# A change to a kernel

A Trainium2 kernel in raw Bass for eight cores. Each change is traced through the code before it is run; then its result is given, and at the end why.

## The inputs

The reference program's inputs, by name, type and shape, before any split over the cores:

~~~text
L0_attn_x: float32 [8, 512, 128]
L0_attn_Wq: float32 [128, 128]
L0_attn_bq: float32 [128]
L0_attn_Wk: float32 [128, 128]
L0_attn_bk: float32 [128]
L0_attn_Wv: float32 [128, 128]
L0_attn_bv: float32 [128]
L0_attn_Wo: float32 [128, 128]
L0_attn_bo: float32 [128]
L0_ffn_g1: float32 [128]
L0_ffn_be1: float32 [128]
L0_ffn_mix_w: float32 [128, 128]
L0_ffn_mix_b: float32 [128]
L0_ffn_g2: float32 [128]
L0_ffn_be2: float32 [128]
L0_ffn_router_w: float32 [128, 8]
L0_ffn_w1: float32 [8, 128, 512]
L0_ffn_b1: float32 [8, 512]
L0_ffn_w2: float32 [8, 512, 128]
L0_ffn_b2: float32 [8, 128]
L0_c: float32 [8, 128]
L0_wmod: float32 [128, 768]
L1_attn_phase: float32 [4, 128]
L1_attn_Wq: float32 [128, 512]
L1_attn_bq: float32 [512]
L1_attn_Wk: float32 [128, 512]
L1_attn_bk: float32 [512]
L1_attn_Wv: float32 [128, 512]
L1_attn_bv: float32 [512]
L1_attn_Wo: float32 [512, 128]
L1_attn_bo: float32 [128]
L1_ffn_Wqkv: float32 [6, 128, 3072]
L1_ffn_q_scale: float32 [6, 64]
L1_ffn_k_scale: float32 [6, 64]
L1_ffn_Wo: float32 [6, 1024, 128]
L1_ffn_ln_g: float32 [6, 128]
L1_ffn_ln_b: float32 [6, 128]
L1_ffn_W1: float32 [6, 128, 682]
L1_ffn_b1: float32 [6, 682]
L1_ffn_W2: float32 [6, 341, 128]
L1_ffn_b2: float32 [6, 128]
L1_c: float32 [8, 128]
L1_wmod: float32 [128, 768]
~~~

## The kernel

This version passes the check below. Parts that the changes do not touch are left out, as marked.

~~~python
from contextlib import ExitStack
import numpy as np
import concourse.bass as bass
from concourse import mybir
F32 = mybir.dt.float32
BF16 = mybir.dt.bfloat16
ACT = mybir.ActivationFunctionType
ALU = mybir.AluOpType
AX_X = mybir.AxisListType.X
CORES = 8
B, T, D = 1, 512, 128
P = 128
# ... lines 13 to 16 left out
BANK = 512
# ... lines 18 to 20 left out
H1, HD1, TB = 4, 128, 32
DEPTH, H2, HD2, WIN = 6, 16, 64, 32
INNER = H2 * HD2
# ... lines 24 to 78 left out
        self.nc, self.ctx, self.uses = nc, ctx, {}
# ... lines 80 to 82 left out
    def sb(self, ctx, name, shape, dt=F32):
        return ctx.enter_context(self.nc.sbuf_tensor(self.fresh(name), shape, dt))
    def ps(self, ctx, name, shape, dt=F32):
# ... lines 86 to 88 left out
class Norm:
    def __init__(self, core, ctx, source, target, scale, shift, bank=None):
        self.S, self.source, self.target, self.scale, self.shift = core, source, target, scale, shift
        self.before = core.normed
# ... lines 93 to 115 left out
    def apply(self, dve, i):
        dve.wait_ge(self.S.norm_sems["rstd"], self.count(i))
        dve.tensor_tensor(self.work[:, i, :], self.centered_ps[:, i, :], self.work[:, i, :],
                          ALU.mult).then_inc(self.S.norm_sems["scaled"], 1)
        dve.wait_ge(self.S.norm_sems["scaled"], self.count(i))
        to = self.target(i)
        for r, ap in to if isinstance(to, list) else [(slice(0, P), to)]:
            ins = dve.tensor_scalar(ap, self.work[r, i, :], self.scale[r, :], self.shift[r, :], ALU.mult, ALU.add)
# ... lines 124 to 128 left out
def prelude(core, A, C):
    nc, S = core.nc, core
    x_loaded, square_loaded, cond_loaded, weights_loaded, rest_loaded = (
        core.sem(n) for n in ("x_loaded", "square_loaded", "cond_loaded", "weights_loaded", "rest_loaded"))
    S.wmod_loaded = [core.sem(f"wmod{l}_loaded") for l in range(2)]
    turned, taken, silu_ready, mod_done, w_turned = (
        core.sem(n) for n in ("x_turned", "x_taken", "silu_ready", "mod_done", "w_turned"))
    with ExitStack() as ctx:
# ... lines 137 to 146 left out
        with nc.Block() as block:
# ... lines 148 to 164 left out
            def _(pe):
# ... lines 166 to 178 left out
                for j in range(2):
                    mm = modulation(core, pe, pm[:, j:j + 1], 0, j)
                mm.then_inc(mod_done, 1)
# ... lines 182 to 221 left out
def finish_modulation(core, dve):
    S, raw = core, core.mod_raw
# ... lines 224 to 233 left out
    for j in (2, 5):
        sign, size = S.gate_sign[:, :], S.gate_size[:, :]
        ordered(dve.tensor_scalar(sign, raw[:, :, j], 0.0, 2.0, ALU.is_ge, ALU.mult))
        ordered(dve.tensor_scalar(sign, sign, 1.0, None, ALU.subtract))
        ordered(dve.scalar_tensor_tensor(out=size, in0=raw[:, :, j], scalar=-1.0, in1=raw[:, :, j], op0=ALU.mult, op1=ALU.max))
        ordered(dve.tensor_scalar(size, size, 0.25, None, ALU.max))
        ordered(dve.tensor_tensor(S.mod[:, :, j, 0], sign, size, ALU.mult))
def attention0(core, loads, load_mask):
    nc, S = core.nc, core
    names = ("projected rope_step rotated parts_step v_done v_ready spilled_q spilled_k score_done max_ready part_step "
             "mod_done mod_taken maxt_done rows_taken rows_ready gated st_done exp_done pv_done o_ready ot_done onorm_step of_done of_ready "
# ... lines 245 to 248 left out
    GH = 4
    NG = H0 // GH
# ... lines 251 to 256 left out
    RING, MAXB = 5, 3
# ... lines 258 to 262 left out
    with ExitStack() as ctx:
# ... lines 264 to 271 left out
        mx = core.sb(ctx, "a0_max", [P, NG, TT, GH])
# ... lines 273 to 277 left out
        on = tb[:, 0, :].rearrange("p (c m) -> p c m", c=TT)
        of, os_, mb = ta[:, 0, :], qk, parts[0:NP * GH, 0, 0:2, :]
        ring = core.ps(ctx, "a0_ring", [P, RING, BANK])
# ... lines 281 to 298 left out
        with nc.Block() as block:
# ... lines 300 to 308 left out
            def _(sp):
# ... lines 310 to 315 left out
                for g in range(NG):
# ... lines 317 to 322 left out
            def _(pe):
                def project(i):
                    pe.matmul(ring[:, i, :], S.w0[:, (0, 4, 1, 5)[i], :], S.h[:, 0, :], start=True,
                              stop=True).then_inc(sm["projected"], 1)
                def values():
                    for c in range(TT):
                        mm = pe.matmul(t1[:, P * c:P * c + P], S.h[:, 0, P * c:P * c + P], S.w0[:, 2, :], start=True, stop=True)
                    mm.then_inc(sm["v_done"], 1)
# ... lines 331 to 342 left out
                def turn_out(g):
# ... lines 344 to 346 left out
                    pe.wait_ge(sm["rows_taken"], min(g + 2, NG))
# ... lines 348 to 350 left out
                def turn_normed():
                    pe.wait_ge(sm["onorm_step"], 2 * NG)
                    pe.wait_ge(sm["rows_taken"], NG)
# ... lines 354 to 359 left out
                def largest(n):
# ... lines 361 to 365 left out
                    pe.matmul(ring[:, n % MAXB, :], qs[0:KR, 0, n // TT, P * (n % TT):P * (n % TT) + P],
                              qs[0:KR, 1, n // TT, :], start=True, stop=True).then_inc(sm["score_done"], 1)
                def scores(n):
# ... lines 369 to 374 left out
                    if before:
                        pe.wait_ge(sm["exp_done"], before[-1] + 1)
                    elif n >= NS - LAG:
                        pe.wait_ge(sm["max_ready"], NS)
                    pe.matmul(ring[:, score_bank[n], :], qs[0:KM, 1, GH * g + j, P * c:P * c + P], qs[0:KM, 0, GH * g + j, :],
                              start=True, stop=True).then_inc(sm["st_done"], 1)
                def weighted(q):
# ... lines 382 to 388 left out
                    for n in range(QB * q, QB * q + QB):
                        j = n % GH
                        pe.wait_ge(sm["exp_done"], n + 1)
# ... lines 392 to 396 left out
                for l in range(2):
                    pe.wait_ge(S.wmod_loaded[l], 16)
                    for j in range(2 if l == 0 else 0, 6):
                        mm = modulation(core, pe, og[:, 1, 6 * l + j:6 * l + j + 1], l, j)
                mm.then_inc(sm["mod_done"], 1)
                pe.wait_ge(sm["rope_step"], 4)
                for step in range(NS + LAG):
# ... lines 404 to 412 left out
                    if step >= GS and step % GS == 2 and step // GS <= NG:
                        turn_maxima(step // GS - 1)
                weighted(NS // QB - 1)
                turn_out(NG - 1)
# ... lines 417 to 419 left out
            def _(act):
                def exp(n):
# ... lines 422 to 424 left out
                    act.activation(pt[:, n % NPT, :], ring[:, score_bank[n], :], ACT.Exp, scale=float(HD0) ** -0.5).then_inc(sm["exp_done"], 1)
# ... lines 426 to 438 left out
                for step in range(GS, NS + LAG):
                    if step % GS == 2 and step // GS <= NG:
# ... lines 441 to 446 left out
                copy_out(NG - 1)
# ... lines 448 to 450 left out
            def _(dve):
                def rope(i):
                    table, to = ((S.cos0, ta), (S.sin0, tb))[i % 2]
                    at = 2 * (i % 2) + i // 2
                    dve.wait_ge(sm["projected"], i + 1)
                    dve.scalar_tensor_tensor(out=to[:, i // 2, :], in0=ring[:, i, :], scalar=S.bq[:, at:at + 1], in1=table[:, :],
                                             op0=ALU.add, op1=ALU.mult).then_inc(sm["rope_step"], 1)
# ... lines 458 to 477 left out
                def maximum(n):
                    h, c = n // TT, n % TT
                    dve.wait_ge(sm["score_done"], n + 1)
                    dve.tensor_reduce(mx[:, h // GH, c, h % GH:h % GH + 1], ring[:, n % MAXB, :], AX_X, ALU.max,
# ... lines 482 to 499 left out
                def normalize(g):
# ... lines 501 to 505 left out
                    dve.tensor_tensor(o, t[:, :, :, 0:HD0], rc[:, :, :].unsqueeze(3).broadcast_to([P, TT, GH, HD0]),
                                      ALU.mult).then_inc(sm["onorm_step"], 1)
# ... lines 508 to 519 left out
                dve.tensor_tensor(gated_bias[:, :], S.bo0[:, :], S.mod[:, 0, 2, :], ALU.mult).then_inc(sm["gated"], 1)
# ... lines 521 to 530 left out
                normalize(NG - 1)
                dve.wait_ge(sm["y_done"], 1)
                dve.wait_ge(sm["gated"], 2)
                dve.scalar_tensor_tensor(out=S.xr[:, 0, :], in0=t1[:, :], scalar=S.mod[:, 0, 2, 0:1], in1=S.xr[:, 0, :],
                                         op0=ALU.mult, op1=ALU.add)
def norms_and_mix(core, gb, gains, mix_w, mix_b, mix_loaded):
    nc, S = core.nc, core
# ... lines 538 to 587 left out
def experts_stage(core, attention, later_loads, cast, rw, b1, b2, low, loaded, w1, w2):
    nc, S = core.nc, core
    FC = F0 // P
# ... lines 591 to 593 left out
    with ExitStack() as ctx:
# ... lines 595 to 607 left out
        py = core.ps(ctx, "ex_py", [P, 2, BANK])
# ... lines 609 to 611 left out
        LOGITS = NB1 + NB2
        with nc.Block() as block:
# ... lines 614 to 617 left out
            def _(pe):
# ... lines 619 to 637 left out
                def down(e):
                    if e >= 2:
                        pe.wait_ge(sm["y_ready"], e - 1)
                    for f in range(FC):
                        n = e * FC + f
                        pe.wait_ge(sm["h_ready"], n + 1)
                        mm = pe.matmul(py[:, e % 2, :], w2[:, e, f, :], hs[:, n % (2 * FC), :], start=(f == 0), stop=(f == FC - 1))
                    mm.then_inc(sm["y_done"], 1)
# ... lines 646 to 648 left out
                for c in range(TT):
                    mm = pe.matmul(pl[:, LOGITS + E0 * c:LOGITS + E0 * c + E0], S.n[:, 0, P * c:P * c + P], rw[:, :], start=True,
                                   stop=True)
                mm.then_inc(sm["logits"], 1)
# ... lines 653 to 699 left out
            def _(dve):
# ... lines 701 to 721 left out
                ordered(dve.tensor_tensor(pr[:, :, :], pr[:, :, :], wide(total), ALU.mult))
# ... lines 723 to 725 left out
                ordered(dve.tensor_tensor(eq[:, :, :], eq[:, :, :], low[:, :].unsqueeze(1).broadcast_to([P, TT, E0 * E0]),
                                          ALU.mult))
# ... lines 728 to 730 left out
                ordered(dve.tensor_tensor(pr[:, :, :], pr[:, :, :], rank[:, :, :], ALU.mult))
# ... lines 732 to 742 left out
                for e in range(E0):
# ... lines 744 to 748 left out
                    if e == E0 - 1:
                        dve.wait_ge(sm["acc_ready"], E0 - 1)
                        dve.scalar_tensor_tensor(out=S.xr[:, 0, :], in0=acc[:, :], scalar=S.mod[:, 0, 5, 0:1], in1=S.xr[:, 0, :],
                                                 op0=ALU.mult, op1=ALU.add).then_inc(sm["summed"], 1)
                        dve.wait_ge(sm["y_done"], E0)
                    dve.scalar_tensor_tensor(out=ys[:, e % 2, :], in0=py[:, e % 2, :], scalar=b2t[:, e:e + 1], in1=cs[:, e % 2, :],
                                             op0=ALU.add, op1=ALU.mult).then_inc(sm["y_ready"], 1)
                dve.wait_ge(sm["y_ready"], E0)
                dve.wait_ge(sm["summed"], 1)
                dve.scalar_tensor_tensor(out=S.xr[:, 0, :], in0=ys[:, (E0 - 1) % 2, :], scalar=S.mod[:, 0, 5, 0:1], in1=S.xr[:, 0, :],
                                         op0=ALU.mult, op1=ALU.add)
def ffn0(core, A, C, attention, layers):
    nc, S = core.nc, core
# ... lines 762 to 769 left out
        S.experts_loaded, gains, cast = core.sem("experts_loaded"), core.sem("gains_loaded"), core.sem("pick_loaded")
        def loads(sp):
            for i, n in enumerate(("g1", "be1", "g2", "be2")):
                sp.dma_start(gb[:, i:i + 1], column(A["L0_ffn_" + n])).then_inc(gains, 16)
            sp.dma_start(mix_w[:, :], A["L0_ffn_mix_w"]).then_inc(mix_loaded, 16)
            sp.dma_start(mix_b[:, :], column(A["L0_ffn_mix_b"])).then_inc(mix_loaded, 16)
            sp.dma_start(rw[:, :], A["L0_ffn_router_w"]).then_inc(router_loaded, 16)
            sp.dma_start(b1[:, :], A["L0_ffn_b1"].rearrange("e (c p) -> (e c) p", p=P)).then_inc(router_loaded, 16)
            sp.dma_start(b2[:, :], A["L0_ffn_b2"]).then_inc(router_loaded, 16)
            sp.dma_start(low[:, :], C["lower"]).then_inc(router_loaded, 16)
            sp.dma_start(w1[:, :, :], A["L0_ffn_w1"].rearrange("e d f -> d e f")).then_inc(S.experts_loaded, 16)
            sp.dma_start(w2[:, :, :, :], A["L0_ffn_w2"].rearrange("e (c p) d -> p e c d", p=P)).then_inc(S.experts_loaded, 16)
        def later_loads(sp):
            attention.load(sp, A)
            layers.load_first(sp, A, C)
        def load_small(pool):
            pool.dma_start(S.pick[:, :, :].rearrange("p h m -> p (h m)"), C["pick"]).then_inc(cast, 16)
            pool.dma_start(S.identb[:, :], C["ident"]).then_inc(cast, 16)
            attention.load_small(pool, A, C)
            layers.load_mask(pool, C)
        attention0(core, loads, load_small)
        norms_and_mix(core, gb, gains, mix_w, mix_b, mix_loaded)
        experts_stage(core, attention, later_loads, cast, rw, b1, b2, low, router_loaded, w1, w2)
class Attention1:
    def __init__(self, core, ctx):
        self.core = core
        sb = lambda name, shape, dt=F32: core.sb(ctx, "a1_" + name, shape, dt)
        self.wq, self.wk, self.wv = (sb("w" + n, [P, H1 * HD1]) for n in "qkv")
        self.wo, self.bqk, self.bo, self.bv = sb("wo", [P, H1, P]), sb("bqk", [P, 2, H1]), sb("bo", [P, 1]), sb("bv", [P, HD1])
        self.mask, self.mask4 = sb("mask", [P, P], BF16), sb("mask4", [P, 4, P], BF16)
        self.phase, self.rounded = sb("phase", [P, H1]), sb("round", [P, 2, H1])
        self.reduced, self.trig, self.tbias = sb("reduced", [P, 2, H1]), sb("trig", [P, 2, H1]), sb("tbias", [P, 2, H1])
        self.loaded, self.small_loaded = core.sem("a1_loaded"), core.sem("a1_small_loaded")
        self.trig_step, self.sin_done, self.mask_ready = (core.sem("a1_" + n) for n in ("trig_step", "sin_done", "mask_ready"))
    LOADS, SMALL_LOADS = 16 * 9, 16 * 4
    def load(self, sp, A):
        for n, ap in (("L1_attn_Wq", self.wq), ("L1_attn_Wk", self.wk), ("L1_attn_Wv", self.wv)):
            sp.dma_start(ap[:, :], A[n]).then_inc(self.loaded, 16)
        sp.dma_start(self.wo[:, :, :], A["L1_attn_Wo"].rearrange("(h d) o -> d h o", d=HD1)).then_inc(self.loaded, 16)
        sp.dma_start(self.bo[:, :], column(A["L1_attn_bo"])).then_inc(self.loaded, 16)
        for g in range(H1):
            sp.dma_start(self.bv[TB * g:TB * g + TB, :],
                         A["L1_attn_bv"][HD1 * g:HD1 * g + HD1].partition_broadcast(TB)).then_inc(self.loaded, 16)
    def load_small(self, pool, A, C):
        pool.dma_start(self.mask[:, :], C["mask1"]).then_inc(self.small_loaded, 16)
        with self.core.nc.allow_non_contiguous_dma("small vectors turned onto the partitions"):
            pool.dma_start(self.bqk[:, 0, :], A["L1_attn_bq"].rearrange("(h d) -> d h", d=HD1)).then_inc(self.small_loaded, 16)
            pool.dma_start(self.bqk[:, 1, :], A["L1_attn_bk"].rearrange("(h d) -> d h", d=HD1)).then_inc(self.small_loaded, 16)
            pool.dma_start(self.phase[:, :], A["L1_attn_phase"].rearrange("h d -> d h")).then_inc(self.small_loaded, 16)
    REDUCTIONS = 13
    def reduce_phase(self, dve):
        TWO_PI = 2 * np.pi
        TP_HI = float(np.float32(6.28125))
        TP_LO = float(TWO_PI - 6.28125)
        MAGIC = 1.5 * 2.0 ** 23
        ph, rnd, red = self.phase, self.rounded, self.reduced
        n = 0
        def ordered(ins):
            nonlocal n
            n += 1
            ins.then_inc(self.trig_step, 1)
            dve.wait_ge(self.trig_step, n)
        dve.wait_ge(self.small_loaded, self.SMALL_LOADS)
        for part in range(2):
            ordered(dve.tensor_scalar(rnd[:, part, :], ph[:, :], 1.0 / TWO_PI, 0.25 if part == 0 else 0.0,
                                      ALU.mult, ALU.add))
            ordered(dve.tensor_scalar(rnd[:, part, :], rnd[:, part, :], MAGIC, None, ALU.add))
            ordered(dve.tensor_scalar(rnd[:, part, :], rnd[:, part, :], MAGIC, None, ALU.subtract))
            ordered(dve.scalar_tensor_tensor(out=red[:, part, :], in0=rnd[:, part, :], scalar=-TP_HI, in1=ph[:, :],
                                             op0=ALU.mult, op1=ALU.add))
            ordered(dve.scalar_tensor_tensor(out=red[:, part, :], in0=rnd[:, part, :], scalar=-TP_LO,
                                             in1=red[:, part, :], op0=ALU.mult, op1=ALU.add))
            if part == 0:
                ordered(dve.tensor_scalar(red[:, part, :], red[:, part, :], float(np.pi / 2), None, ALU.add))
            ordered(dve.tensor_scalar(red[:, part, :], red[:, part, :], 3.1415925, -3.1415925, ALU.min, ALU.max))
        dve.tensor_copy(self.mask4[:, :, :], self.mask[:, :].unsqueeze(1).broadcast_to([P, 4, P])).then_inc(self.mask_ready, 1)
    def sine(self, act):
        act.wait_ge(self.trig_step, self.REDUCTIONS)
        act.activation(self.trig[:, :, :], self.reduced[:, :, :], ACT.Sin).then_inc(self.sin_done, 1)
    def run(self):
        nc, S, me = self.core.nc, self.core, self
# ... lines 851 to 857 stand in the diff
        ROWS = GB * TB // H1
        SCALE = float(HD1) ** -0.5
# ... lines 860 to 866 stand in the diff
            gated_bias = S.sb(ctx, "a1_gated_bias", [P, 1])
            ring = S.ps(ctx, "a1_ring", [P, 4, BANK])
            ps = S.ps(ctx, "a1_s", [P, 2, BANK])
            po = S.ps(ctx, "a1_po", [P, BANK])
# ... lines 871 to 883 stand in the diff
                        normalize(pool, g)
                @block.tensor
                def _(pe):
                    def project(h, k):
                        if h >= 2:
                            pe.wait_ge(sem["keys_ready" if k else "queries_ready"], PARTS * (h - 1))
                        w = me.wk if k else me.wq
                        pe.matmul(ring[:, 2 * k + h % 2, :], w[:, HD1 * h:HD1 * h + HD1], S.h[:, 0, :], start=True,
                                  stop=True).then_inc(sem["projected"], 1)
                    def values(g):
                        if g >= 2:
                            pe.wait_ge(sem["values_ready"], g - 1)
                        for i in range(GB):
                            t0 = TB * (GB * g + i)
                            for h in range(H1):
                                mm = pe.matmul(ring[TB * h:TB * h + TB, g % 2, P * i:P * i + P], S.h[:, 0, t0:t0 + TB],
                                               me.wv[:, HD1 * h:HD1 * h + HD1], start=True, stop=True)
                        mm.then_inc(sem["values_done"], 1)
                    def scores(g):
                        if g >= 2:
                            pe.wait_ge(sem["centered"], g - 1)
                        if g == 0:
                            pe.wait_ge(me.mask_ready, 1)
                            pe.wait_ge(sem["queries_ready"], PARTS * H1)
                            pe.wait_ge(sem["keys_ready"], PARTS * H1)
                        pe.matmul(ps[:, g % 2, :], S.identb[:, :], me.mask4[:, :, :].rearrange("p n m -> p (n m)"), start=True,
                                  stop=False, skip_group_check=True)
                        for i in range(GB):
                            for part in range(PARTS):
                                mm = pe.matmul(ps[:, g % 2, P * i:P * i + P],
                                               qp[:, part, GB * g + i, :, :].rearrange("p h t -> p (h t)"),
                                               kp[:, part, GB * g + i, :, :].rearrange("p h t -> p (h t)"),
# ... lines 916 to 922 stand in the diff
                            tr = pe.transpose(ring[:, 2 + g % 2, P * i:P * i + P], pn[:, g % 2, i, :], S.ident[:, :])
                        tr.then_inc(sem["weights_turned"], 1)
# ... lines 925 to 934 stand in the diff
                        to = py[:, ROWS * H1 * g:ROWS * H1 * (g + 1)] if g < NG - 1 else ps[:, 0, 0:ROWS * H1]
                        for j in range(H1):
                            mm = pe.matmul(to, me.wo[:, j, :], ot[:, j, :, ROWS * g:ROWS * (g + 1)], start=(j == 0),
                                           stop=(j == H1 - 1), skip_group_check=True)
                        mm.then_inc(sem["out_done"], 1)
                    for i in range(HALVES):
                        norm.center(pe, i)
                    for i in range(HALVES):
                        norm.mean(pe, i)
                    pe.wait_ge(me.loaded, me.LOADS)
                    for i in range(HALVES):
                        norm.applied(pe, i)
                    for h in range(H1):
                        for k in range(2):
                            project(h, k)
                    pe.wait_ge(sem["queries_ready"], PARTS * (H1 - 1))
                    values(0)
                    for s in range(NG + 2):
                        if s < NG:
                            scores(s)
                            if s:
# ... lines 956 to 967 stand in the diff
                    def queries(h):
                        act.wait_ge(sem["projected"], 2 * h + 1)
                        for part in range(PARTS):
                            act.activation(qp[:, part, :, h, :], ring[:, h % 2, :].rearrange("p (n t) -> p n t", t=TB),
                                           ACT.Identity, bias=tbias[:, part, h:h + 1],
                                           scale=trig[:, part, h:h + 1]).then_inc(sem["queries_ready"], 1)
                    def exp(g):
                        act.wait_ge(sem["centered"], g + 1)
                        act.activation(pr[:, g % 2, :, :], pr[:, g % 2, :, :], ACT.Exp, scale=SCALE).then_inc(sem["exp_done"], 1)
                    def take_turned(g):
                        act.wait_ge(sem["weights_turned"], g + 1)
                        if g >= 2:
                            act.wait_ge(sem["weighed"], g - 1)
                        act.activation(at[:, g % 2, :, :].rearrange("p n (j q) -> p n j q", j=H1),
                                       ring[:, 2 + g % 2, :].rearrange("p (n q j) -> p n j q", n=GB, j=H1), ACT.Identity).then_inc(sem["turned_ready"], 1)
                    for i in range(HALVES):
                        norm.square(act, i)
                    for i in range(HALVES):
                        norm.rstd(act, i)
                    act.wait_ge(sem["bias_turned"], PARTS)
                    for h in range(H1):
                        queries(h)
                    for s in range(NG + 1):
                        if s < NG:
                            exp(s)
                        if s:
                            take_turned(s - 1)
                @block.vector
                def _(dve):
                    def keys(h):
                        dve.wait_ge(sem["projected"], 2 * h + 2)
                        for part in range(PARTS):
                            dve.tensor_scalar(kp[:, part, :, h, :], ring[:, 2 + h % 2, :].rearrange("p (n t) -> p n t", t=TB),
                                              bqk[:, 1, h:h + 1], trig[:, part, h:h + 1], ALU.add,
                                              ALU.mult).then_inc(sem["keys_ready"], 1)
                    def center(g):
                        scores = ps[:, g % 2, :].rearrange("p (n m) -> p n m", m=P)
                        dve.wait_ge(sem["scored"], g + 1)
                        dve.tensor_reduce(mx[:, g % 2, :], scores, AX_X, ALU.max).then_inc(sem["maxima_ready"], 1)
                        dve.wait_ge(sem["maxima_ready"], g + 1)
                        if g >= 2:
                            dve.wait_ge(sem["weights_ready"], g - 1)
                        dve.tensor_tensor(pr[:, g % 2, :, :], scores, mx[:, g % 2, :].unsqueeze(2).broadcast_to([P, GB, P]),
# ... lines 1011 to 1019 stand in the diff
                        dve.tensor_reduce(su[:, g % 2, :], pr[:, g % 2, :, :], AX_X, ALU.add).then_inc(sem["totals_ready"], 1)
                        dve.wait_ge(sem["totals_ready"], g + 1)
                        dve.reciprocal(rs[:, g % 2, :], su[:, g % 2, :]).then_inc(sem["rtotals_ready"], 1)
# ... lines 1023 to 1029 stand in the diff
                    dve.wait_ge(me.sin_done, 1)
                    for part in range(PARTS):
                        dve.tensor_tensor(tbias[:, part, :], trig[:, part, :], bqk[:, 0, :], ALU.mult).then_inc(sem["bias_turned"], 1)
                    dve.tensor_tensor(gated_bias[:, :], me.bo[:, :], S.mod[:, 1, 2, :], ALU.mult).then_inc(sem["bias_gated"], 1)
                    dve.wait_ge(sem["bias_gated"], 1)
                    dve.tensor_scalar(S.xr[:, 0, :], S.xr[:, 0, :], gated_bias[:, 0:1], None, ALU.add).then_inc(sem["stream_biased"], 1)
                    for h in range(H1):
                        keys(h)
                    for s in range(NG + 2):
# ... lines 1039 to 1050 stand in the diff
                        y = py[:, ROWS * H1 * g:ROWS * H1 * (g + 1)] if g < NG - 1 else ps[:, 0, 0:ROWS * H1]
                        x = S.xr[:, 0, :].rearrange("p (h g r) -> p g h r", h=H1, g=NG)[:, g, :, :]
                        dve.scalar_tensor_tensor(out=x, in0=y.rearrange("p (h r) -> p h r", h=H1),
                                                 scalar=S.mod[:, 1, 2, 0:1], in1=x, op0=ALU.mult, op1=ALU.add)
NPAIR = H2 // 2
NW = P // WIN
HALF = P // 2
TILES = DEPTH * TT
PAIRS = TILES // 2
PAIR = 2 * P
FFC = 3
FF_ROWS = [P, P, DI - 2 * P]
KEYS = [3 * WIN, P]
def half_shifted(x, t0, n):
    return x[:, t0:t0 + n]
def in_place(x, t0, n):
    return [(slice(0, HALF), x[0:HALF, t0:t0 + n]), (slice(HALF, P), x[HALF:P, t0 + 1:t0 + n + 1])]
class LocalLayers:
    def __init__(self, core, ctx):
        self.core = core
        sb = lambda name, shape, dt=F32: core.sb(ctx, "la_" + name, shape, dt)
        self.wqkv, self.wo = sb("wqkv", [P, 2, 3 * INNER]), sb("wo", [P, 2, NPAIR, P])
        self.qks = sb("qks", [P, 2, 2, HD2])
        self.w1, self.w2 = sb("w1", [P, 2, 2 * DI]), sb("w2", [P, 2, FFC, P])
        self.b1, self.b2, self.lnp = sb("b1", [P, 2, 2 * FFC]), sb("b2", [P, 2]), sb("ln", [P, 2, 2])
        self.rope = sb("rope", [P, 2, TT, 2, HD2])
        self.mask = sb("mask", [P, 2, 2 * WIN], BF16)
        self.weights_a = [core.sem(f"la_attention_weights{i}") for i in range(2)]
        self.weights_f = [core.sem(f"la_feedforward_weights{i}") for i in range(2)]
        self.loaded, self.mask_loaded = core.sem("la_tables_loaded"), core.sem("la_mask_loaded")
    LOADS_A, LOADS_F = 3 * 16, 11 * 16
    def load_attention(self, sp, A, l):
        done, w = self.weights_a[l % 2], l % 2
        sp.dma_start(self.wqkv[:, w, :], A["L1_ffn_Wqkv"][l]).then_inc(done, 16)
        sp.dma_start(self.qks[:, w, 0, :], A["L1_ffn_q_scale"][l].partition_broadcast(P)).then_inc(done, 16)
        sp.dma_start(self.qks[:, w, 1, :], A["L1_ffn_k_scale"][l].partition_broadcast(P)).then_inc(done, 16)
    def load_feedforward(self, sp, A, l):
        done, w = self.weights_f[l % 2], l % 2
        last = FF_ROWS[FFC - 1]
        sp.dma_start(self.wo[:, w, :, :], A["L1_ffn_Wo"][l].rearrange("(a p) d -> p a d", p=P)).then_inc(done, 16)
        sp.dma_start(self.w1[:, w, :], A["L1_ffn_W1"][l]).then_inc(done, 16)
        sp.dma_start(self.w2[:, w, 0:2, :], A["L1_ffn_W2"][l][0:2 * P, :].rearrange("(a p) d -> p a d", p=P)).then_inc(done, 16)
        sp.dma_start(self.w2[0:last, w, 2, :], A["L1_ffn_W2"][l][2 * P:DI, :]).then_inc(done, 16)
        with self.core.nc.allow_non_contiguous_dma("small vectors turned onto the partitions"):
            for c in range(2):
                sp.dma_start(self.b1[:, w, FFC * c:FFC * c + 2],
                             A["L1_ffn_b1"][l][DI * c:DI * c + 2 * P].rearrange("(a p) -> p a", p=P)).then_inc(done, 16)
                sp.dma_start(self.b1[0:last, w, FFC * c + 2:FFC * c + 3],
                             column(A["L1_ffn_b1"][l][DI * c + 2 * P:DI * c + DI])).then_inc(done, 16)
            for ap, n in ((self.b2[:, w:w + 1], "b2"), (self.lnp[:, w, 0:1], "ln_g"), (self.lnp[:, w, 1:2], "ln_b")):
                sp.dma_start(ap, column(A["L1_ffn_" + n][l])).then_inc(done, 16)
    def load_first(self, sp, A, C):
        for i, n in enumerate(("cos2", "sin2")):
            sp.dma_start(self.rope[:, i, :, :, :].rearrange("p t k d -> p (t k d)"), C[n]).then_inc(self.loaded, 16)
        for l in range(2):
            self.load_attention(sp, A, l)
            self.load_feedforward(sp, A, l)
    def load_mask(self, pool, C):
        pool.dma_start(self.mask[:, :, :].rearrange("p n m -> p (n m)"), C["mask2"]).then_inc(self.mask_loaded, 16)
    @staticmethod
    def bank_uses():
        place, counts = {}, {}
        for k in range(SLOTS):
            for name, stage, *rest in TENSOR_SLOT:
                if 0 <= k - stage < PAIRS and name != "ff_mean":
                    *which, bank = rest
                    use = (name, 2 * (k - stage) + which[0], *which[1:]) if name in TILE_STEPS else (name, k - stage, *which)
                    key = (name in WIDE_USES, bank)
                    counts[key] = counts.get(key, 0) + 1
                    place[use] = (bank, counts[key])
        return place
    def run(self, A, result):
        nc, S, me = self.core.nc, self.core, self
        sem = {n: S.sem("la_" + n) for n in (
            "zeroed weights_zeroed tables_ready projected squared raw_sums sums_ready ln_step norms_ready rotated rotated_last "
            "scaled turned scored maxima_ready centered exp_ready totals_ready rtotals_ready weights_ready "
            "weights_turned weighed out_done v_done ff_centered ff_squared ff_var ff_ln ff_rstd ff_scaled ff_normed "
            "ff_up ff_gelu ff_down floor_set stream_done out_turned out_taken out_stored").split()}
        moved = [S.sem(f"la_bank{i}_moved_out") for i in range(4)]
        wide_moved = [S.sem(f"la_wide_bank{i}_moved_out") for i in range(2)]
# ... lines 1131 to 1133 left out
        with ExitStack() as ctx:
# ... lines 1135 to 1168 left out
            with nc.Block() as block:
                @block.tensor
                def _(pe):
# ... lines 1172 to 1181 left out
                    def project(n, m, _):
# ... lines 1183 to 1194 left out
                        for half in range(2):
                            at = INNER * m + BANK * half
                            mm = pe.matmul(to[:, half, :], x, me.wqkv[:, w, at:at + BANK], start=True, stop=True)
                        mm.then_inc(sem["projected"], 1)
                    def values(n, _):
                        to = wide_bank("values", n)
                        x = half_shifted(xs(n // TT), P * (n % TT), P)
                        for half in range(2):
                            at = 2 * INNER + BANK * half
                            mm = pe.matmul(to[:, half, :], x, me.wqkv[:, layer_of(n) % 2, at:at + BANK],
                                           start=True, stop=True)
                        mm.then_inc(sem["v_done"], 1)
                    def turn(n, m, g, _):
                        to = bank("turn", n, m, g)
                        pe.wait_ge(sem["scaled"], 2 * n + m + 1)
                        for j in range(4):
                            at = g * BANK + P * j
                            tr = pe.transpose(to[:, P * j:P * j + P], qkn[:, m, at:at + P], S.ident[:, :])
                        tr.then_inc(sem["turned"], 1)
                    def score(n, u, _):
# ... lines 1215 to 1219 left out
                        for p in range(NPAIR):
                            for w in (2 * u, 2 * u + 1):
                                r, at = HALF * (w % 2), P * i + WIN * w
                                mm = pe.matmul(to[r:r + HALF, HALF * p:HALF * p + HALF], qb[:, n % 2, p, w, :],
                                               kt[:, p, at:at + 2 * WIN], start=True, stop=True, skip_group_check=True)
                        mm.then_inc(sem["scored"], 1)
                    def turn_weights(n, u, v, _):
                        to, keys = bank("turn_weights", n, u, v), KEYS[u]
                        pe.wait_ge(sem["weights_ready"], 2 * n + u + 1)
                        for j in range(NPAIR // 2):
                            tr = pe.transpose(to[0:keys, P * j:P * j + P], pn[:, (2 * n + u) % 4, NPAIR // 2 * v + j, 0:keys], S.ident[:, :])
                        tr.then_inc(sem["weights_turned"], 1)
                    def weigh(n, u, _):
# ... lines 1233 to 1238 left out
                        for p in range(NPAIR):
# ... lines 1240 to 1242 left out
                            for h in range(2):
                                at = P * p + HD2 * h
                                values = vp[0:keys, n % 2, at:at + HD2] if u == 0 else vn[0:keys, n % 4, at:at + HD2]
                                weights = pt[0:keys, u, p, :].rearrange("k (w h t) -> k w h t", w=2, h=2)[:, :, h, :]
                                mm = pe.matmul(to[HD2 * h:HD2 * h + HD2, HALF * p:HALF * p + HALF], values, weights, start=True,
                                               stop=True, skip_group_check=True)
                        mm.then_inc(sem["weighed"], 1)
                    def out(n, _):
                        to = bank("out", n)
                        if n % TT == 0:
                            pe.wait_ge(me.weights_f[layer_of(n) % 2], me.LOADS_F * (layer_of(n) // 2 + 1))
                        for u in range(2):
                            j, count = place[("weigh", n, u)]
                            pe.wait_ge(moved[j], count)
                        for p in range(NPAIR):
                            mm = pe.matmul(to[:, 0:P], me.wo[:, layer_of(n) % 2, p, :], os_[:, n % 2, p, :], start=(p == 0),
                                           stop=(p == NPAIR - 1))
                        mm.then_inc(sem["out_done"], 1)
# ... lines 1261 to 1280 left out
                    def ff_down(b, _):
                        to = bank("ff_down", b)
                        for c, rows in enumerate(FF_ROWS):
                            j, count = place[("ff_up", b, c)]
                            pe.wait_ge(moved[j], count)
                            mm = pe.matmul(to[:, 0:PAIR], me.w2[0:rows, b // 2 % 2, c, :], fs[0:rows, c, :], start=(c == 0),
                                           stop=(c == FFC - 1))
                        mm.then_inc(sem["ff_down"], 1)
# ... lines 1289 to 1301 left out
                def _(sp):
                    def lay(n):
                        j, count = place[("values", n)]
                        sp.wait_ge(wide_moved[j], count)
                        if n >= 2:
                            sp.wait_ge(sem["weighed"], 2 * (n - 2) + 1)
# ... lines 1308 to 1330 left out
                def _(pool):
                    def tables(l):
# ... lines 1333 to 1338 left out
                        pool.tensor_tensor(cs[:, w, 0, :, :, :], me.rope[:, 0, :, :, :],
                                           scales.unsqueeze(1).broadcast_to([P, TT, 2, HD2]), ALU.mult)
                        for half in range(2):
                            to, other = slice(hd * half, hd * half + hd), slice(hd * (1 - half), hd * (1 - half) + hd)
                            ins = pool.tensor_tensor(cs[:, w, 1, :, :, to], me.rope[:, 1, :, :, to],
                                                     scales[:, :, other].unsqueeze(1).broadcast_to([P, TT, 2, hd]), ALU.mult)
# ... lines 1345 to 1352 left out
                    def scale(n, m):
# ... lines 1354 to 1358 left out
                        pool.tensor_tensor(qkn[:, m, :].rearrange("p (h d) -> p h d", h=H2),
                                           t1[:, m, :].rearrange("p (h d) -> p h d", h=H2),
                                           rn[:, m, :].unsqueeze(2).broadcast_to([P, H2, HD2]), ALU.mult).then_inc(sem["scaled"], 1)
# ... lines 1362 to 1366 left out
                    def normalize(n, u):
                        i, keys = (2 * n + u) % 4, slice(WIN * u, WIN * u + 3 * WIN)
                        pool.wait_ge(sem["rtotals_ready"], 2 * n + u + 1)
                        pool.tensor_tensor(pn[:, i, :, keys], pn[:, i, :, keys],
                                           rs[:, i, :].unsqueeze(2).broadcast_to([P, NPAIR, 3 * WIN]),
                                           ALU.mult).then_inc(sem["weights_ready"], 1)
# ... lines 1373 to 1386 left out
                def _(act):
# ... lines 1388 to 1413 left out
                    def take_k(n, g):
# ... lines 1415 to 1418 left out
                        at = WIN + P * (n % TT)
                        act.activation(kt[:, 4 * g:4 * g + 4, at:at + P], mid[:, j, :].rearrange("p (a t) -> p a t", a=4),
                                       ACT.Identity).then_inc(moved[j], 1)
                    def exps(n, u):
# ... lines 1423 to 1426 left out
                        if n >= 2:
                            act.wait_ge(sem["weights_turned"], 4 * (n - 2) + 2 * u + 2)
                        for w in range(2):
                            r, at = slice(HALF * w, HALF * w + HALF), WIN * (u + w)
                            ins = act.activation(pn[r, i, :, at:at + 2 * WIN], pr[r, u, :, :], ACT.Exp, scale=QK_SCALE)
                        ins.then_inc(sem["exp_ready"], 1)
                    def take_v(n):
# ... lines 1434 to 1436 left out
                        if n >= 4:
                            act.wait_ge(sem["weighed"], 2 * (n - 3))
# ... lines 1439 to 1441 left out
                    def take_weights(n, u, v):
                        j, _ = place[("turn_weights", n, u, v)]
                        act.wait_ge(sem["weights_turned"], 4 * n + 2 * u + v + 1)
                        if n:
                            act.wait_ge(sem["weighed"], 2 * (n - 1) + u + 1)
                        act.activation(pt[0:KEYS[u], u, NPAIR // 2 * v:NPAIR // 2 * v + NPAIR // 2, :],
                                       mid[0:KEYS[u], j, :].rearrange("p (a t) -> p a t", t=P), ACT.Identity).then_inc(moved[j], 1)
                    def take_weighed(n, u):
                        j, _ = place[("weigh", n, u)]
                        act.wait_ge(sem["weighed"], 2 * n + u + 1)
                        if n >= 2:
                            act.wait_ge(sem["out_done"], n - 1)
# ... lines 1454 to 1492 left out
                def _(dve):
# ... lines 1494 to 1503 left out
                    def rope(n, m):
# ... lines 1505 to 1512 left out
                        dve.tensor_tensor(t1[:, m, :].rearrange("p (h d) -> p h d", h=H2), raw,
                                          cs[:, w, 0, i, m, :].unsqueeze(1).broadcast_to([P, H2, HD2]), ALU.mult)
                        to2 = t2[:, m, :].rearrange("p (h d) -> p h d", h=H2)
                        for half in range(2):
                            to, other = slice(hd * half, hd * half + hd), slice(hd * (1 - half), hd * (1 - half) + hd)
                            ins = dve.tensor_tensor(to2[:, :, to], raw[:, :, other],
                                                    cs[:, w, 1, i, m, to].unsqueeze(1).broadcast_to([P, H2, hd]), ALU.mult)
# ... lines 1520 to 1536 left out
                    def totals(n, u):
                        i, count = (2 * n + u) % 4, 2 * n + u + 1
                        dve.wait_ge(sem["exp_ready"], count)
                        dve.tensor_reduce(su[:, i, :], pn[:, i, :, WIN * u:WIN * u + 3 * WIN], AX_X, ALU.add).then_inc(sem["totals_ready"], 1)
                        dve.wait_ge(sem["totals_ready"], count)
                        dve.reciprocal(rs[:, i, :], su[:, i, :]).then_inc(sem["rtotals_ready"], 1)
                    def add_x(n):
                        j, _ = place[("out", n)]
                        dve.wait_ge(sem["out_done"], n + 1)
                        at = P * (n % TT)
                        for (r, to), (_, x) in zip(in_place(S.xb, at, P), in_place(xs(n // TT), at, P)):
                            ins = dve.tensor_tensor(to, mid[r, j, 0:P], x, ALU.add)
                        ins.then_inc(moved[j], 1)
                    def ff_norm(b):
# ... lines 1551 to 1553 left out
                        dve.tensor_tensor(fw[:, 1, :], mid[:, j, 0:PAIR], fw[:, 1, :], ALU.mult).then_inc(moved[j], 1)
# ... lines 1555 to 1557 left out
                        dve.tensor_scalar(fh[:, :], fw[:, 1, :], me.lnp[:, w, 0:1], me.lnp[:, w, 1:2], ALU.mult,
                                          ALU.add).then_inc(sem["ff_normed"], 1)
                    def ff_gate(b, c):
# ... lines 1561 to 1563 left out
                        dve.scalar_tensor_tensor(out=fs[0:rows, c, :], in0=mid[0:rows, j, PAIR:],
                                                 scalar=me.b1[0:rows, b // 2 % 2, c:c + 1], in1=fg[0:rows, c, :],
                                                 op0=ALU.add, op1=ALU.mult).then_inc(moved[j], 1)
                    def ff_add(b):
                        j, _ = place[("ff_down", b)]
                        dve.wait_ge(sem["ff_down"], b + 1)
                        at = PAIR * (b % 2)
                        for (r, to), (_, x) in zip(in_place(xs(b // 2 + 1), at, PAIR), in_place(S.xb, at, PAIR)):
# ... lines 1572 to 1588 left out
                    for i in range(HALVES):
# ... lines 1590 to 1592 left out
                        for r, x in in_place(xs(DEPTH), HT * i, HT):
                            ins = dve.scalar_tensor_tensor(out=to[r, :], in0=x, scalar=S.mod[r, 1, 5, 0:1], in1=to[r, :],
                                                           op0=ALU.mult, op1=ALU.add)
# ... lines 1596 to 1639 left out
        S = Core(nc, ctx)
        S.xr = S.sb(ctx, "xr", [P, B, T])
        S.xa = S.sb(ctx, "xa", [P, 2, T + 1])
        S.xb = S.sb(ctx, "xb", [P, T + 1])
        layers = LocalLayers(S, ctx)
        S.square = S.sb(ctx, "square", [P, 4, P])
        S.ident, S.mean, S.center, S.swap0 = (S.square[:, i, :] for i in range(4))
        S.identb = S.sb(ctx, "identb", [P, P], BF16)
        S.mod = S.sb(ctx, "mod", [P, 2, 6, B])
        S.mod_raw = S.sb(ctx, "mod_raw", [P, 2, 6])
        S.gate_sign, S.gate_size = S.sb(ctx, "gate_sign", [P, 2]), S.sb(ctx, "gate_size", [P, 2])
        S.eps = S.sb(ctx, "eps", [P, 1])
        S.half_range = S.sb(ctx, "half_range", [P, 1])
        front = ctx.enter_context(ExitStack())
        S.h = S.sb(front, "h", [P, B, T])
        attention = Attention1(S, front)
        l0 = ctx.enter_context(ExitStack())
        S.n = S.sb(l0, "normed", [P, B, T])
        S.rope0 = S.sb(l0, "rope0", [P, 2, T])
        S.cos0, S.sin0 = S.rope0[:, 0, :], S.rope0[:, 1, :]
        S.pick = S.sb(l0, "pick", [P, E0, P], BF16)
        S.bq = S.sb(l0, "bq", [P, 4])
        S.bo0 = S.sb(l0, "bo0", [P, 1])
        S.bv0 = S.sb(l0, "bv0", [P, P])
        S.w0 = S.sb(l0, "w0", [P, 6, P])
        S.silu, S.wmod = S.sb(l0, "cond_silu", [P, 2]), S.sb(l0, "wmod", [P, 2, 6 * P])
        S.normed = 0
        S.norm_sems = {n: S.sem("norm_" + n) for n in ("centered", "squared", "variance", "ln", "rstd", "scaled", "applied")}
        S.mod_step = S.sem("modulation_step")
        S.constants_set = S.sem("constants_set")
# ... lines 1670 to 1703 left out
~~~

## The check

Each version is built for the chip and then run in the instruction-level simulator with its race detector on. The run must end, and the outputs must be finite and agree with the reference within bounds. A version can fail by a data race, a semaphore race, a deadlock, NaN or inf, wrong values, a read of memory that it has not written, or a refusal by the build. The simulator fills memory that was never written with NaN and refuses most reads of bytes that still belong to an earlier tile.

## Change 1, to the kernel above

~~~diff
--- before.py
+++ after.py
@@ -851,7 +851,7 @@
         bqk, trig, tbias = self.bqk, self.trig, self.tbias
         sem = {n: S.sem("a1_" + n) for n in (
             "bias_turned projected queries_ready keys_ready scored values_done values_ready maxima_ready centered "
-            "exp_done totals_ready rtotals_ready weights_ready weights_turned turned_ready weighed output_ready out_done "
+            "exp_done totals_ready rtotals_ready weights_ready last_weights_ready weights_turned turned_ready weighed output_ready out_done "
             "bias_gated stream_biased").split()}
         NB, GB = T // TB, 4
         NG = NB // GB
@@ -860,7 +860,7 @@
         PARTS = 2
         with ExitStack() as ctx:
             qp, kp = (S.sb(ctx, "a1_" + n, [P, PARTS, NB, H1, TB]) for n in "qk")
-            vs = S.sb(ctx, "a1_v", [P, 2, GB, HD1])
+            vs = S.sb(ctx, "a1_v", [P, NG, GB, HD1])
             pr, pn, at = (S.sb(ctx, "a1_" + n, [P, 2, GB, P]) for n in ("p", "pn", "pt"))
             mx, su, rs = (S.sb(ctx, "a1_" + n, [P, 2, GB]) for n in ("max", "sum", "rsum"))
             ot = S.sb(ctx, "a1_o", [P, H1, H1, T // H1])
@@ -871,13 +871,15 @@
             py = S.ps(ctx, "a1_py", [P, BANK])
             norm = Norm(S, ctx, half_of(S.xr), half_of(S.h), S.mod[:, 1, 1, 0:1], S.mod[:, 1, 0, 0:1],
                         ps[:, :, :].rearrange("p i (s t) -> p i s t", s=2))
+            def weighed_bank(g):
+                return po if g < 2 else ring[:, g % 2, :]
             with nc.Block() as block:
                 def normalize(eng, g):
                     eng.wait_ge(sem["rtotals_ready"], g + 1)
                     if g >= 2:
                         eng.wait_ge(sem["weights_turned"], g - 1)
                     eng.tensor_tensor(pn[:, g % 2, :, :], pr[:, g % 2, :, :], rs[:, g % 2, :].unsqueeze(2).broadcast_to([P, GB, P]),
-                                      ALU.mult).then_inc(sem["weights_ready"], 1)
+                                      ALU.mult).then_inc(sem["weights_ready" if g < NG - 1 else "last_weights_ready"], 1)
                 @block.gpsimd
                 def _(pool):
                     for g in range(NG - 1):
@@ -916,7 +918,10 @@
                                                start=False, stop=(part == PARTS - 1), skip_group_check=True)
                         mm.then_inc(sem["scored"], 1)
                     def turn(g):
-                        pe.wait_ge(sem["weights_ready"], g + 1)
+                        if g < NG - 1:
+                            pe.wait_ge(sem["weights_ready"], g + 1)
+                        else:
+                            pe.wait_ge(sem["last_weights_ready"], 1)
                         if g >= 2:
                             pe.wait_ge(sem["turned_ready"], g - 1)
                         for i in range(GB):
@@ -925,10 +930,11 @@
                     def weigh(g):
                         pe.wait_ge(sem["turned_ready"], g + 1)
                         pe.wait_ge(sem["values_ready"], g + 1)
-                        if g:
-                            pe.wait_ge(sem["output_ready"], g)
+                        if g == 1:
+                            pe.wait_ge(sem["output_ready"], 1)
+                        to = weighed_bank(g)
                         for i in range(GB):
-                            mm = pe.matmul(po[:, P * i:P * i + P], vs[:, g % 2, i, :], at[:, g % 2, i, :], start=True, stop=True)
+                            mm = pe.matmul(to[:, P * i:P * i + P], vs[:, g, i, :], at[:, g % 2, i, :], start=True, stop=True)
                         mm.then_inc(sem["weighed"], 1)
                     def out(g):
                         pe.wait_ge(sem["output_ready"], g + 1)
@@ -956,12 +962,14 @@
                                 values(s)
                         if 1 <= s < NG:
                             turn(s - 1)
-                        if s >= 3:
-                            out(s - 3)
+                        if s == 3:
+                            out(0)
                         if s >= 2:
                             weigh(s - 2)
                         if s == NG:
                             turn(s - 1)
+                        if s >= NG:
+                            out(s - 3)
                     out(NG - 1)
                 @block.scalar
                 def _(act):
@@ -1011,9 +1019,7 @@
                                           ALU.subtract).then_inc(sem["centered"], 1)
                     def add_bias(g):
                         dve.wait_ge(sem["values_done"], g + 1)
-                        if g >= 2:
-                            dve.wait_ge(sem["weighed"], g - 1)
-                        dve.tensor_tensor(vs[:, g % 2, :, :], ring[:, g % 2, :].rearrange("p (n m) -> p n m", m=HD1),
+                        dve.tensor_tensor(vs[:, g, :, :], ring[:, g % 2, :].rearrange("p (n m) -> p n m", m=HD1),
                                           me.bv[:, :].unsqueeze(1).broadcast_to([P, GB, HD1]), ALU.add).then_inc(sem["values_ready"], 1)
                     def totals(g):
                         dve.wait_ge(sem["exp_done"], g + 1)
@@ -1023,7 +1029,7 @@
                     def take_output(g):
                         dve.wait_ge(sem["weighed"], g + 1)
                         dve.tensor_copy(ot[:, :, :, ROWS * g:ROWS * (g + 1)].rearrange("p j h (n r) -> p n (j h) r", n=GB),
-                                        po[:, :].rearrange("p (n q r) -> p n q r", n=GB, r=ROWS // GB)).then_inc(sem["output_ready"], 1)
+                                        weighed_bank(g).rearrange("p (n q r) -> p n q r", n=GB, r=ROWS // GB)).then_inc(sem["output_ready"], 1)
                     for i in range(HALVES):
                         norm.apply(dve, i)
                     dve.wait_ge(me.loaded, me.LOADS)
@@ -1039,12 +1045,12 @@
                         if s < NG:
                             center(s)
                             add_bias(s)
-                        if s >= 2:
-                            take_output(s - 2)
                         if s < NG:
                             totals(s)
                         if s == NG - 1:
                             normalize(dve, s)
+                        if s >= 2:
+                            take_output(s - 2)
                     dve.wait_ge(sem["stream_biased"], 1)
                     for g in range(NG):
                         dve.wait_ge(sem["out_done"], max(g + 1, NG - 1))
~~~

### Trace

1. The hunks, in order.
- `sem` gains `last_weights_ready`.
- `vs` grows from `[P, 2, GB, HD1]` to `[P, NG, GB, HD1]`.
- `weighed_bank(g)` names `po` for g < 2 and `ring[:, g % 2, :]` otherwise.
- `normalize` increments `last_weights_ready` for g = NG - 1.
- `turn` waits on it for that g.
- `weigh` waits on `output_ready` only for g = 1, writes `weighed_bank(g)` and reads `vs[:, g, ...]`.
- The PE loop moves `out(1)` and `out(2)` behind `weigh` and `turn`.
- `add_bias` loses its `weighed` wait and writes `vs[:, g]`.
- `take_output` reads `weighed_bank(g)`.
- On DVE `take_output(s - 2)` moves behind `totals` and `normalize`.

2. Constants: T = 512 and TB = 32 give NB = 16; GB = 4 gives NG = 4; ROWS = 4·32/4 = 32. `vs` grows by 2·4·128·4 = 4096 bytes per partition. The printed tensors alive here are roughly 57 KiB of persistent data and layer weights, 12 KiB in `front` and 61 KiB in this stage. That is far from the roughly 208 KiB usable, so 4 KiB closes at once. No PSUM is added.

3. PE order after the change: projections, values(0); scores(0); scores(1), values(1), turn(0); scores(2), values(2), turn(1), weigh(0); scores(3), values(3), turn(2), out(0), weigh(1); weigh(2), turn(3), out(1); weigh(3), out(2); out(3). Each function runs once per g, since `s >= NG` gives out(1) and out(2), and `s == 3` gives out(0).

DVE order: center, add_bias, totals for 0 and for 1; the same for 2, then take_output(0); center(3), add_bias(3), totals(3), normalize(3), take_output(1); take_output(2); take_output(3).

ACT is unchanged: exp(0); exp(1), take_turned(0); exp(2), take_turned(1); exp(3), take_turned(2); take_turned(3).

4. Does weigh(2) overwrite values still unread in ring bank 0? values(2) writes that bank and add_bias(2) reads it, then increments `values_ready` to 3. weigh(2) has `pe.wait_ge(sem["values_ready"], g + 1)`, that is 3. The bank is free by then. For weigh(3) the bank is 1, its reader is add_bias(3), and the wait is for 4. Query reads of banks 0 and 1 ended earlier: scores(0) waits for `queries_ready` 8. No later PE work writes banks 0 or 1, as turn(3) uses `2 + g % 2` = 3.

5. Is there a PSUM bank conflict, by the rule in the Trainium skill's PSUM page that two engines may not touch one bank and quadrant together? During weigh(2) in bank 0, DVE may still read `po` in take_output(1), and ACT may read ring 2 or 3. During weigh(3) in bank 1, DVE may read bank 0 in take_output(2). All are different banks. take_output(2) waits for `weighed` 3, incremented by the last matmul of weigh(2); that page's neighbour on TensorE says matmuls complete in program order. turn(3) in bank 3 needs take_turned(1) finished, and `turned_ready` ≥ 2 says so.

6. `po` has writers weigh(0) and weigh(1). Between them stands `if g == 1: pe.wait_ge(sem["output_ready"], 1)`, after take_output(0). Nothing writes `po` later, so the missing waits at g = 2 and 3 protected nothing that still exists. As to `start=True`, each 128-column product is a single-matmul group, so cleared bits hurt no open sum.

7. `vs`: with four slots nothing is overwritten, and the dropped `weighed` wait guarded slot reuse. Write `vs[:, g, :, :]` and read `vs[:, g, i, :]` agree, ordered by `values_ready` g + 1. Slot 3 is within NG.

8. `at` keeps two slots. take_turned(2) waits for `weighed` 1 and take_turned(3) for 2, so weigh(0) and weigh(1) have read. weigh(2) waits for `turned_ready` 3, weigh(3) for 4.

9. Is a semaphore met by two sources? `weights_ready` is now raised only by Pool, g = 0, 1, 2, to 3. Its waits are turn: 1, 2, 3, and center(2): 1, center(3): 2. None asks for 4. `last_weights_ready` is raised once by DVE and waited for at 1 in turn(3). The split matters, because normalize(3) no longer stands behind take_output(2) and could otherwise increment before Pool's third. All other counters keep one engine each.

10. normalize(3) on DVE writes `pn[:, 1]`. It waits for `weights_turned` 2, so turn(1) has read it, and turn(1) followed Pool's write. It reads `rs[:, 1]` after `rtotals_ready` 4, and `pr[:, 1]` after totals(3) waited for `exp_done` 4. Pool may run normalize(2) meanwhile, on slot 0 of `pn`, `pr` and `rs`. They are disjoint. The reuse of `rs` in totals(2) follows center(2)'s wait for `weights_ready` 1; totals(3) follows the wait for 2.

11. Deadlock by hand.
- totals(2) now precedes take_output(0). It needs exp(2), hence `centered` 3; ACT has take_turned(0) before it, needing turn(0), already ahead of scores(2). No need for `output_ready`.
- center(3) needs scores(3), behind weigh(0), which needs `turned_ready` 1 and `values_ready` 1. Both come.
- totals(3) needs exp(3), behind take_turned(1), which needs turn(1). PE issued it at s = 2.
- normalize(3) needs turn(1) only. take_output(1) needs weigh(1), behind turn(2) and out(0). turn(2) needs Pool's g = 2, out of totals(2). out(0) needs take_output(0), before center(3) on DVE.
- weigh(2) needs take_turned(2), behind exp(3); available.
- turn(3) needs normalize(3), which DVE issues before take_output(1) and without need of weigh(2).
- out(1) needs take_output(1); weigh(3) needs take_turned(3), `weighed` 2 and turn(3); out(2) needs take_output(2), whose weigh(2) is past. out(3) needs take_output(3). Everything drains.

12. `py` and `ps`: out(0..2) write disjoint columns 0, 128, 256 of `py`, each a complete four-matmul group before the next opens. The final DVE reads wait for `out_done` 3 at least, then 4. out(3) writes `ps` bank 0, last read by center(2), long behind `output_ready` 4. `ot` slices are disjoint by `ROWS * g`, and out(g) waits for g + 1.

13. Shapes and form: `ring[:, g % 2, :]` is [P, 512]; with n = 4 and r = 8, q is 16, as for `po`. One question is that `weighed_bank` returns bare `po` for g < 2, so `.rearrange` is called on the tensor rather than on `po[:, :]`. The Bass description shows `tensor.rearrange(...)`, and slicing works on either. No printed line calls it on a bare PSUM tensor, so a small doubt stays. The DVE copy takes one PSUM input and writes SBUF; the matmul writes fp32 PSUM; both are legal.

14. Weighing: no race, cycle or stale index appeared. The riskiest new access is weigh(2) and weigh(3) writing ring banks 0 and 1, closed by `pe.wait_ge(sem["values_ready"], g + 1)`. The early normalize(3) is covered by its own semaphore. The remaining risk is the bare `po`, which would be a build refusal. The forecast is a pass.

Verdict before the run: it passes the check (chance of passing: 88 in 100).

### Result

The version passed the check. It also gave the right result on a Trainium2 chip.

## Why change 1 passed

A near version failed with a semaphore race:

~~~text
SemaphoreRace: DVE (I-2092) increments semaphore 200:a1_weights_ready from 3 to 4 and is not ordered after PE (I-1922)'s wait for it >= 3, which can be met by Pool (I-1773) (incremented it to 3) and also by this update: on hardware the wait may pass after either.
~~~

From that version to this one:

~~~diff
--- before.py
+++ after.py
@@ -852,5 +852,5 @@
         sem = {n: S.sem("a1_" + n) for n in (
             "bias_turned projected queries_ready keys_ready scored values_done values_ready maxima_ready centered "
-            "exp_done totals_ready rtotals_ready weights_ready weights_turned turned_ready weighed output_ready out_done "
+            "exp_done totals_ready rtotals_ready weights_ready last_weights_ready weights_turned turned_ready weighed output_ready out_done "
             "bias_gated stream_biased").split()}
         NB, GB = T // TB, 4
@@ -880,5 +880,5 @@
                         eng.wait_ge(sem["weights_turned"], g - 1)
                     eng.tensor_tensor(pn[:, g % 2, :, :], pr[:, g % 2, :, :], rs[:, g % 2, :].unsqueeze(2).broadcast_to([P, GB, P]),
-                                      ALU.mult).then_inc(sem["weights_ready"], 1)
+                                      ALU.mult).then_inc(sem["weights_ready" if g < NG - 1 else "last_weights_ready"], 1)
                 @block.gpsimd
                 def _(pool):
@@ -919,5 +919,8 @@
                         mm.then_inc(sem["scored"], 1)
                     def turn(g):
-                        pe.wait_ge(sem["weights_ready"], g + 1)
+                        if g < NG - 1:
+                            pe.wait_ge(sem["weights_ready"], g + 1)
+                        else:
+                            pe.wait_ge(sem["last_weights_ready"], 1)
                         if g >= 2:
                             pe.wait_ge(sem["turned_ready"], g - 1)
~~~

The weak place is the last `normalize`. Change 1 moves `take_output(s - 2)` behind it on DVE. In the kernel before the change, `take_output(1)` came first at s = 3 and waited for `weighed` 2. On PE, `weigh(1)` follows `turn(2)`, so PE's wait for `weights_ready` >= 3 had passed before DVE added the fourth count.

After the move, and with the `weighed` wait gone from `add_bias`, DVE needs only work up to `totals(3)` and `weights_turned` 2. None of that follows `turn(2)`'s wait or Pool's third increment. In the near version, DVE still raised `a1_weights_ready` "from 3 to 4". The message says that PE's wait for >= 3 can be met by Pool and also by this update. The deciding rule: an increment that could meet a `>=` wait in place of one that the wait counts must be ordered after that wait, or after the increments that the wait counted. From the code, an early DVE count could let `turn(2)` read `pn[:, 0]` before Pool had finished it; that outcome was not run.

The passing version sends the last count to `last_weights_ready`, through `sem["weights_ready" if g < NG - 1 else "last_weights_ready"]`. `turn(3)` waits for it at 1. Pool alone then raises `weights_ready`, to 3, and the waits on it ask for at most 3.

The new writes of `weigh(2)` and `weigh(3)` into ring banks 0 and 1 are ordered after `add_bias` by `pe.wait_ge(sem["values_ready"], g + 1)`.

The trace in hindsight. The forecast was right. Step 9 decided it: it saw two engines on one counter and why the split matters.

Step 9 is false in "no longer stands behind take_output(2)". At s = 3 the call that used to come before `normalize(3)` was `take_output(1)`.

Step 5 is false in saying that during weigh(2) "ACT may read ring 2 or 3". `weigh(2)` waits for `turned_ready` 3, so `take_turned(0)` to `take_turned(2)` are done, and `turn(3)` is issued only after `weigh(2)`. ACT reads neither bank then.

Step 13's doubt about `.rearrange` on bare `po` was a guess about the builder; the pass settles it.

To carry over. When a change moves a wait-bearing call behind an increment on a semaphore that two engines raise, check that every smaller wait on it, or the increments that this wait counts, are still ordered before the second engine's increment, or that the two have separate semaphores.
